# Two graph attention layers over neighbour lists, with residual and normalisation

A Trainium2 kernel in Tile, and a series of changes to it. Each change is traced through the code, then its result is given.

The kernel turns the adjacency matrix into neighbour lists of at most 40 entries, sorts the nodes by list length, and runs two attention layers over 22 blocks of nodes. Each layer gathers neighbour rows by indirect DMA into ring slots, scores them on the Vector engine, and sums the weighted rows by matmuls into PSUM in `lay.sums`. Generators such as `close`, `norm` and `turn` split a block's later work into steps, which the unit loop advances between the work of other blocks. Layer 0 writes its rows to `X1S` and scatters them to `T1`, and layer 1 gathers from `T1` and scatters to `out`. The dependency tracking derives the waits for data from the order of accesses in the code, and `flag` reports whether the lists fitted.

## The inputs

The reference program's inputs, by name, type and shape:

~~~text
x: float32 [2708, 1024]
adj: int32 [2708, 2708]
L0_gnn_Wf: float32 [1024, 1024]
L0_gnn_bf: float32 [1024]
L0_gnn_Wg: float32 [1024, 1024]
L0_gnn_bg: float32 [1024]
L0_gnn_W: float32 [1024, 1024]
L0_gnn_bW: float32 [1024]
L1_gnn_W: float32 [1024, 1024]
L1_gnn_a1: float32 [1024, 1]
L1_gnn_a2: float32 [1024, 1]
~~~

## The kernel

This version passes the check below. Parts that the changes do not touch are left out, as marked.

~~~python
from contextlib import ExitStack
import concourse.bass as bass
import concourse.tile as tile
from concourse import mybir
from concourse.masks import make_identity
from concourse._compat import with_exitstack
F32 = mybir.dt.float32
BF16 = mybir.dt.bfloat16
I32 = mybir.dt.int32
AF = mybir.ActivationFunctionType
ALU = mybir.AluOpType
AX = mybir.AxisListType
NEG = -9000000000000000.0
BIG = 3.4028234663852886e38
SLOPE = 0.2
EPS = 1e-5
def split_nodes(n):
    if n % 128 == 0:
        return [128] * (n // 128)
    nb = n // 128 + 1
    for k in range(nb):
        last = n - 128 * (nb - 1 - k) - 112 * k
        if 96 < last <= 128:
            return [128] * (nb - 1 - k) + [112] * k + [last]
    raise ValueError(n)
CAP = 40
NONE = 8192
SORTED = [10] + [7] * 4 + [6] * 13 + [5] * 30 + [4] * 28 + [3] * 9
BLOCKS = [
# ... lines 30 to 38 left out
GROUPS = [84]
# ... lines 40 to 42 left out
TILES = [SORTED[_g] for _g in GROUPS]
class InOrder:
    def __init__(self, tc, engine):
        self.tc, self.engine, self.last = tc, engine, None
    def __getattr__(self, name):
        op = getattr(self.engine, name)
        def run(*args, **kwargs):
            made = self.tc.keep_in_program_order(op(*args, **kwargs))
            if self.last is not None:
                self.tc.add_manual_dep(
                    made.ins, self.last,
                    mybir.DependencyInfo(mybir.DependencyClass.NoSync, mybir.DependencyReason.DATA),
                    reason="in order")
            self.last = made.ins.name
            return made
        return run
# ... lines 59 to 80 left out
def listed_path(ctx, tc, x, adj, Wf, bf, Wg, bg, W, bW, W1, a1, a2, out):
    nc = tc.nc
    P = 128
    N, D = x.shape
    KC = D // P
    H = D // 512
    TW = D + 4
    NB = (N + P - 1) // P
    nsize = [min(P, N - P * b) for b in range(NB)]
    NG = (N + 31) // 32
# ... lines 91 to 94 left out
    QT = CAP // 4
    Q = 4
# ... lines 97 to 101 left out
    const = ctx.enter_context(tc.tile_pool(name="const", bufs=1))
    small = ctx.enter_context(tc.tile_pool(name="small", bufs=3))
    dram = ctx.enter_context(tc.tile_pool(name="dram", bufs=1, space=bass.MemoryType.DRAM))
    ps_t = ctx.enter_context(tc.tile_pool(name="ps_t", bufs=2, space=bass.MemoryType.PSUM))
    ps_m = ctx.enter_context(tc.tile_pool(name="ps_m", bufs=2, space=bass.MemoryType.PSUM))
    ps_s = ctx.enter_context(tc.tile_pool(name="ps_s", bufs=1, space=bass.MemoryType.PSUM))
    LD = dram.tile([N * Q, QT], I32, name="LD")
    T1 = dram.tile([N, TW], F32, name="T1")
    X1S = dram.tile([N, D], F32, name="X1S")
    ident = const.tile([P, P], F32, name="ident")
    make_identity(nc, ident)
    ones = const.tile([P, 1], F32, name="ones")
    nc.gpsimd.memset(ones, 1.0)
    ones3 = const.tile([35, P], BF16, name="ones3")
    nc.gpsimd.memset(ones3, 1.0)
    stack = const.tile([P, 32], F32, name="stack")
    rep = const.tile([P, Q, 32], F32, name="rep")
    quad = const.tile([P, Q], F32, name="quad")
# ... lines 120 to 127 left out
    SL = const.tile([P, NG, QT], I32, name="SL")
    SL0 = const.tile([P, NSL0, QT], I32, name="SL0")
    ids = const.tile([P, NB], I32, name="ids")
    nc.gpsimd.memset(ids[:, 0:1], 0)
    idq = const.tile([P, NG], I32, name="idq")
    flag = const.tile([1, 1], I32, name="flag")
    bad = const.tile([P, 4], F32, name="bad")
    f1 = const.tile([P, NB], F32, name="f1")
    nc.gpsimd.memset(f1, 0.0)
    s0 = const.tile([P, 1], F32, name="s0")
    rows3 = const.tile([35, D], BF16, name="rows3")
    c3, b3 = rows3[0:3], rows3[32:35]
    scores = [const.tile([P, Q, QT], F32, name=f"scores{i}") for i in range(2)]
    for t in scores:
        nc.gpsimd.memset(t, 0.0)
    def gather(engine, dst, table, idx, rows=N):
        engine.indirect_dma_start(
            out=dst, out_offset=None, in_=table,
            in_offset=bass.IndirectOffsetOnAxis(ap=idx, axis=0), bounds_check=rows - 1, oob_is_err=False)
    wm = ctx.enter_context(tc.tile_pool(name="wm", bufs=1))
    M = wm.tile([P, KC, D], F32, name="M")
    rb = wm.tile([P, D], F32, name="rb")
    u1b = wm.tile([P, D], F32, name="u1b")
    u2b = wm.tile([P, D], F32, name="u2b")
    NSEG, SEG = 20, 136
    NCL = QT + 1
    with tc.tile_pool(name="pre", bufs=1) as pre:
        iota = pre.tile([P, N], F32, name="iota")
        nc.gpsimd.iota(iota, pattern=[[-1, N]], base=NONE, channel_multiplier=0,
                       allow_small_or_imprecise_dtypes=True)
        L = pre.tile([P, NB, CAP], F32, name="L")
        PL = pre.tile([P, NB, Q, QT], I32, name="PL")
        tot = pre.tile([P, NB], F32, name="tot")
        cnt = pre.tile([P, NB], F32, name="cnt")
        cls = pre.tile([P, NB], F32, name="cls")
# ... lines 163 to 165 left out
        none = pre.tile([P, 1], F32, name="none")
        nc.gpsimd.memset(none, float(NONE))
        def ramp(name, count, step, base, dtype=F32, part=0):
            t = pre.tile([P, count], dtype, name=name)
            nc.gpsimd.iota(t, pattern=[[step, count]], base=base, channel_multiplier=part,
                           allow_small_or_imprecise_dtypes=True)
            return t
# ... lines 173 to 175 left out
        highs = pre.tile([P, NG], F32, name="highs")
        rows512 = ramp("rows512", NB, 512, 0)
        part4 = ramp("part4", 1, 0, 0, part=4)
        lower = pre.tile([P, P], BF16, name="lower")
# ... lines 180 to 182 left out
        early = pre.tile([P, NB, NB], F32, name="early")
# ... lines 184 to 186 left out
        onesb = pre.tile([P, P], BF16, name="onesb")
        nc.gpsimd.memset(onesb, 1.0)
        qcol = pre.tile([P, 1], F32, name="qcol")
# ... lines 190 to 204 left out
        with tc.tile_pool(name="adjp", bufs=3) as adjp, tc.tile_pool(name="cands", bufs=2) as cands, \
                tc.tile_pool(name="wt", bufs=1) as wt, tc.tile_pool(name="stage", bufs=3) as stage:
            def row_parts(rest, dst):
                for i in range(3):
                    t = pre.tile([1, 512], BF16, name="part", bufs=2)
                    nc.gpsimd.tensor_copy(t, rest)
                    nc.gpsimd.dma_start(dst[i:i + 1], t)
                    if i < 2:
                        nxt = pre.tile([1, 512], F32, name="rest", bufs=3)
                        nc.gpsimd.tensor_tensor(nxt, rest, t, op=ALU.subtract)
                        rest = nxt
            WfT = wt.tile([P, KC, D], F32, name="WfT")
            half_tile = lambda: wt.tile([P, KC, 512], F32, name="halfT", bufs=2)
# ... lines 218 to 222 left out
            def load_weights(upto):
                while len(loaded) < min(upto, len(order)):
                    w, k = order[len(loaded)]
                    t = stage.tile([P, D], F32, name="rows")
                    act.dma_start(t, w[k * P:(k + 1) * P, :])
                    loaded.append(t)
            at = iter(range(len(order)))
            def turned(dst):
                n = next(at)
                load_weights(n + 3)
                t = loaded[n]
                for k0 in range(0, KC, 4):
                    pt = ps_t.tile([P, 4, P], F32, name="pt")
                    for i in range(4):
                        pe.transpose(pt[:, i, :], t[:, (k0 + i) * P:(k0 + i + 1) * P], ident)
                    act.copy(dst[:, k0:k0 + 4, :], pt)
            def weights():
                late = []
                def flush():
                    while late:
                        late.pop(0)()
                def m_product(k, h):
                    pm = ps_m.tile([P, H, 512], F32, name="pm")
                    for i in range(KC):
                        pe.matmul(pm[:, 0, :], WfT[:, i, k * P:(k + 1) * P], WgT[h][:, i, :],
                                  start=(i == 0), stop=(i == KC - 1))
                    late.append(lambda: act.copy(M[:, k, h * 512:(h + 1) * 512], pm[:, 0, :]))
                def c_product(h):
                    half = slice(h * 512, (h + 1) * 512)
                    pm = ps_m.tile([P, H, 512], F32, name="pm")
# ... lines 253 to 257 left out
                    def take():
                        crow = pre.tile([1, 512], F32, name="rest", bufs=3)
                        act.copy(crow, pm[0:1, 0, :])
                        act.copy(rb[64:128, half], pm[64:128, 0, :])
                        for q in range(2):
                            act.copy(rb[32 * q:32 * q + 32, half], pm[64 + 32 * q:96 + 32 * q, 0, :])
                        row_parts(crow, c3[:, half])
                    late.append(take)
                def u_product(h, wT):
                    half = slice(h * 512, (h + 1) * 512)
                    pm = ps_m.tile([P, H, 512], F32, name="pm")
# ... lines 269 to 272 left out
                    def take():
                        for j, u in enumerate((u1b, u2b)):
                            mine, other = 64 * j, 64 - 64 * j
                            act.copy(u[mine:mine + 64, half], pm[mine:mine + 64, 0, :])
                            for q in (0, 32):
                                act.copy(u[other + q:other + q + 32, half], pm[mine + q:mine + q + 32, 0, :])
                    late.append(take)
                four = pre.tile([32, P], F32, name="four")
                for i, v in enumerate((bg, bf, a1, a2)):
                    act.dma_start(four[8 * i:8 * i + 8], v.rearrange("(k p) -> k p" if i < 2 else "(k p) o -> k (p o)", p=P))
                cols = pre.tile([P, 4, KC], F32, name="cols")
# ... lines 284 to 287 left out
                pt = ps_t.tile([P, 4, P], F32, name="pt")
# ... lines 289 to 292 left out
                for k in range(KC):
# ... lines 294 to 298 left out
                    if k in (2, 5):
                        half = slice(k // 3 * 512, k // 3 * 512 + 512)
                        brow = pre.tile([1, 512], F32, name="rest", bufs=3)
# ... lines 302 to 306 left out
                t = pre.tile([P, KC], F32, name="bfbg")
                t1 = pre.tile([P, 1], F32, name="bfbg1")
                nc.vector.scalar_tensor_tensor(t, bfc, 1.0, bgc, op0=ALU.mult, op1=ALU.mult, accum_out=t1)
                pt = ps_t.tile([P, 4, P], F32, name="pt")
# ... lines 311 to 334 left out
            def lists(b):
                n = nsize[b]
                t = adjp.tile([P, N], I32, name="adj")
# ... lines 338 to 342 left out
                cand = cands.tile([P, NSEG, 8], F32, name="cand")
# ... lines 344 to 351 left out
                j2 = cands.tile([P, CAP], F32, name="j2")
                nc.vector.tensor_scalar(j2[:n], L[:n, b, :], 0.0, 0.0, op0=ALU.is_gt, op1=ALU.add,
                                        accum_out=cnt[:n, b:b + 1])
                j3 = cands.tile([P, QT], F32, name="j3")
                nc.vector.tensor_scalar(j3[:n], fours[:n], cnt[:n, b:b + 1], 0.0, op0=ALU.is_lt, op1=ALU.add,
                                        accum_out=cls[:n, b:b + 1])
            def keep_lists(b):
                n = nsize[b]
                act.activation(PL[:n, b], L[:n, b].rearrange("p (t q) -> p q t", q=Q), AF.Relu,
                                     scale=-1.0, bias=none[:n])
                act.dma_start(LD.rearrange("(n q) t -> n (q t)", q=Q)[b * P:b * P + n, :],
                                    PL[:n, b].rearrange("p q t -> p (q t)"))
# ... lines 364 to 376 left out
        eq = pre.tile([P, NB, NCL], F32, name="eq")
        gt = pre.tile([P, NB, NCL], F32, name="gt")
        nc.vector.tensor_tensor(eq, bc(cls, 2, [P, NB, NCL]), bc(classes, 1, [P, NB, NCL]), op=ALU.is_equal)
        nc.vector.tensor_tensor(gt, bc(cls, 2, [P, NB, NCL]), bc(classes, 1, [P, NB, NCL]), op=ALU.is_gt)
        sumb = pre.tile([P, 2, NCL], BF16, name="sumb")
# ... lines 382 to 384 left out
        pt = ps_t.tile([P, 4, P], F32, name="pt")
        pe.matmul(pt[:, 0, :NCL], lower, sumb[:, 0, :], start=True, stop=False)
        pe.matmul(pt[:, 0, :NCL], onesb, sumb[:, 1, :], start=False, stop=True)
        same = pre.tile([P, NB, NB], F32, name="same")
        nc.vector.tensor_tensor(same, bc(cls, 2, [P, NB, NB]), bc(cls, 1, [P, NB, NB]), op=ALU.is_equal)
        nc.vector.tensor_mul(same, same, early)
        rank = pre.tile([P, 2, NB], F32, name="rank")
# ... lines 392 to 394 left out
        ranki = pre.tile([P, NB], I32, name="ranki")
        nc.vector.tensor_add(ranki, rank[:, 0, :], rank[:, 1, :])
        hl = pre.tile([P, 2, NB], I32, name="hl")
        nc.vector.tensor_scalar(hl[:, 0, :], ranki, 5, None, op0=ALU.logical_shift_right)
        nc.vector.tensor_scalar(hl[:, 1, :], ranki, 31, None, op0=ALU.bitwise_and)
        hlf = pre.tile([P, 2, NB], F32, name="hlf")
        nc.vector.tensor_copy(hlf, hl)
        low = pre.tile([P, NB, 32], F32, name="low")
        nc.vector.tensor_tensor(low, bc(hlf[:, 1, :], 2, [P, NB, 32]), bc(lows, 1, [P, NB, 32]), op=ALU.is_equal)
        low4 = pre.tile([P, NB, 2, 32], BF16, name="low4")
        act.activation(low4[:, :, 0, :], low, AF.Copy, scale=part4)
        nc.vector.tensor_tensor(low4[:, :, 1, :], low, bc(rows512, 2, [P, NB, 32]), op=ALU.mult)
        hot = pre.tile([P, NB, NG], BF16, name="hot")
# ... lines 408 to 411 left out
        pt = ps_t.tile([P, 4, P], F32, name="pt")
# ... lines 413 to 416 left out
        at64 = pre.tile([64, NG], F32, name="at64")
        nc.vector.tensor_copy(at64, pt[:64, 0, :NG])
        pt = ps_t.tile([P, 4, P], F32, name="pt")
# ... lines 420 to 426 left out
        t = pre.tile([P, NB], F32, name="badt")
        nc.vector.scalar_tensor_tensor(t, tot, 1.0, cnt, op0=ALU.mult, op1=ALU.not_equal, accum_out=bad[:, 1:2])
        t = pre.tile([P, NB], F32, name="badu")
        nc.vector.tensor_scalar(t, cnt, 0.0, 0.0, op0=ALU.is_equal, op1=ALU.add, accum_out=bad[:, 2:3])
        t = pre.tile([P, NB], F32, name="badv")
        nc.vector.tensor_scalar(t, L[:, :, 0], float(NONE), 0.0, op0=ALU.is_gt, op1=ALU.add,
                                accum_out=bad[:, 3:4])
    def turn(rows, n, dst, halves=False):
        pts = []
        for k0 in range(0, KC, 4):
            pt = ps_t.tile([P, 4, P], F32, name="pt")
# ... lines 438 to 448 left out
    def product(n, xT, w, row=None):
        pm = ps_m.tile([P, H, 512], F32, name="pm")
        for h in range(H):
            c = slice(h * 512, (h + 1) * 512)
            if row is not None:
                pe.matmul(pm[:n, h, :], ones3[row:row + 3, :n], rows3[row:row + 3, c], start=True, stop=False)
            for k in range(KC):
                pe.matmul(pm[:n, h, :], xT[:, k, :n], w[:, k, c],
                          start=(row is None and k == 0), stop=(k == KC - 1))
        return pm
    def split_product(xT, w, parts, row=None):
        pm = ps_m.tile([P, H, 512], F32, name="pm")
        for h in range(H):
            c = slice(h * 512, (h + 1) * 512)
            if row is not None:
                pe.matmul(pm[:32, h, :], ones3[row:row + 3, :32], rows3[row:row + 3, c], start=True, stop=False)
            for k in range(KC // Q):
                for p in range(Q):
                    i = p * KC // Q + k
                    pe.matmul(pm[32 * p:32 * p + 32, h, :], xT[:, i, :32], w[:, i, c],
                              start=(k == 0 and (row is None or p > 0)), stop=(k + 1 == KC // Q))
        act.copy(parts, flat(pm))
        yield
        pm = ps_m.tile([P, H, 512], F32, name="pm")
        for h in range(H):
            pe.matmul(pm[:, h, :], rep, parts[:, h * 512:(h + 1) * 512], start=True, stop=True)
        return pm
    def whole(steps):
        while True:
            try:
                next(steps)
            except StopIteration as end:
                return end.value
    flat = lambda pm: pm.rearrange("p h d -> p (h d)")
    def scatter(table, idx, src):
        pool.indirect_dma_start(
            out=table, out_offset=bass.IndirectOffsetOnAxis(ap=idx, axis=0), in_=src,
            in_offset=None, bounds_check=N - 1, oob_is_err=False)
    def norm(z, n, made=None):
        st = small.tile([P, H, 6], F32, name="bst")
        mv = small.tile([P, 2], F32, name="mv")
        for h in range(H):
            if made is not None:
                made(h)
            dve.bn_stats(st[:n, h, :], z[:n, h * 512:(h + 1) * 512])
        dve.bn_aggr(mv[:n], st[:n])
        var, r, t = (small.tile([P, 1], F32, name=s) for s in ("var", "rstd", "newton"))
        dve.tensor_scalar(var[:n], mv[:n, 1:2], EPS, None, op0=ALU.add)
        ri, ti = r.bitcast(I32), t.bitcast(I32)
        dve.tensor_scalar(ti[:n], var.bitcast(I32)[:n], 1, None, op0=ALU.logical_shift_right)
        dve.tensor_scalar(ri[:n], ti[:n], -1.0, float(0x5F3759DF), op0=ALU.mult, op1=ALU.add)
        for _ in range(3):
            dve.tensor_scalar(t[:n], var[:n], r[:n], r[:n], op0=ALU.mult, op1=ALU.mult)
            dve.tensor_scalar(t[:n], t[:n], -0.5, 1.5, op0=ALU.mult, op1=ALU.add)
            dve.tensor_scalar(r[:n], r[:n], t[:n], None, op0=ALU.mult)
        sh = small.tile([P, 1], F32, name="sh")
        dve.tensor_scalar(sh[:n], mv[:n, 0:1], r[:n], -1.0, op0=ALU.mult, op1=ALU.mult)
        yield
        act.activation(z[:n, :D], z[:n, :D], AF.Identity, bias=sh[:n], scale=r[:n])
    MOST = max(sum(TILES[g] for g in gs) for gs in groups)
    class Unit:
        pass
    def cut(most, turns, order):
        units, at = [], 0
        for i, b in enumerate(order):
            u = Unit()
            u.b, u.gs, u.at = b, groups[b], at
            u.G, u.T, u.n = len(u.gs), max(TILES[g] for g in u.gs), nrows[b]
            u.tiles = [(k, g, t) for k, g in enumerate(u.gs) for t in range(TILES[g])]
            u.col = {(k, t): m for m, (k, g, t) in enumerate(u.tiles)}
            u.tiles.sort(key=lambda m: (m[0] // turns, m[2]))
# ... lines 520 to 522 left out
            units.append(u)
        return units
    class Layer:
        def __init__(self, units, rings, width, table, stp):
            self.units, self.table, self.width, self.stp = units, table, width, stp
            self.slots = [(t, i) for t in rings for i in range(t.shape[1])]
            self.count = len(self.slots)
            self.order = [(u, g, t) for u in units for _, g, t in u.tiles]
            assert self.count <= sum(TILES[:NSL0])
            self.next, self.free, self.most = 0, set(), len(self.order)
        def rows(self, m):
            t, k = self.slots[m % self.count]
            return t[:, k, :self.width]
        def gathers(self):
            while self.next < min(self.most, len(self.order)) and (self.next < self.count or self.next - self.count in self.free):
                u, g, t = self.order[self.next]
                idx = SL[:, g, t:t + 1] if self.next >= self.count else SL0[:, g, t:t + 1]
                gather(pool, self.rows(self.next), self.table, idx)
                self.next += 1
        def soft(self, u):
            sc, shape = u.sc, [P, u.G, u.T]
            mq = small.tile([P, Q], F32, name="mq")
            dve.tensor_reduce(mq[:, :u.G], sc, AX.X, ALU.max)
            m4 = small.tile([32, Q, Q], F32, name="m4")
            for q in range(Q):
                dve.tensor_copy(m4[:, :u.G, q], mq[32 * q:32 * q + 32, :u.G])
            m1 = small.tile([32, Q], F32, name="m1")
# ... lines 550 to 554 left out
            u.st = self.stp.tile([P, MOST, 32], F32, name="st")
# ... lines 556 to 565 left out
            u.rs = small.tile([P, Q], F32, name="rs")
            dve.tensor_reduce(u.rs[:, :u.G], sc, AX.X, ALU.add)
        def sums(self, u, po, hooks, y):
            pt = ps_t.tile([P, 4, P], F32, name="pt")
            place = lambda k, h: 32 * ((k + 2 * h) % 4)
            for h in range(H):
                for k in range(u.G):
                    j = place(k, h)
                    pe.matmul(pt[j:j + 32, 0, h:h + 1], stack, u.rs[:, k:k + 1], start=True, stop=True)
            ri = small.tile([P, H], F32, name="ri")
            spans = [(slice(0, P), slice(0, H))] if u.G == 4 else \
                [(slice(j, j + 32), slice(h, h + 1)) for h in range(H) for j in (place(0, h),)]
            for rows, h in spans:
                dve.reciprocal(ri[rows, h], pt[rows, 0, h])
            index = {(k, t): m for m, (k, g, t) in enumerate(u.tiles)}
            queues = []
            for c in range(4):
                two = [(k, h) for h, k in enumerate((c, (c + 2) % 4)) if k < u.G]
                queues.append([(k, h, t) for t in range(u.T) for k, h in two if t < TILES[u.gs[k]]])
            done, halves = 0, {}
            while any(queues):
                now = [q.pop(0) for q in queues if q]
                for k, h, t in now:
                    j = place(k, h)
                    pe.matmul(po[j:j + 32, h, :], u.st[:, u.col[k, t], :],
                              self.rows(u.at + index[k, t])[:, h * 512:(h + 1) * 512],
                              start=(t == 0), stop=(t == TILES[u.gs[k]] - 1))
                for k, h, t in now:
                    halves[k, t] = halves.get((k, t), 0) + 1
                    if halves[k, t] == H:
                        self.free.add(u.at + index[k, t])
                        self.gathers()
                        for f in hooks.get(done, []):
                            f()
                        done += 1
            for k, fs in sorted(hooks.items()):
                if k >= done:
                    for f in fs:
                        f()
            for h in range(H):
                rows = slice(0, P) if u.G == 4 else slice(place(0, h), place(0, h) + 32)
                c = slice(h * 512, (h + 1) * 512)
                act.activation(y[rows, c], po[rows, h, :], AF.Copy, scale=ri[rows, h:h + 1])
    def masked(u):
        o = small.tile([P, Q, QT], F32, name="off")[:, :u.G, :u.T]
        dve.tensor_scalar(o, SL[:, u.gs[0]:u.gs[0] + u.G, :u.T], float(N), -1e30, op0=ALU.is_ge, op1=ALU.mult)
        return o
    def load_lists(b):
        for g in groups[b]:
            gather(pool, SL[:, g, :], LD[:, :], idq[:, g:g + 1], N * Q)
    def spread(v, n, name):
        qd = small.tile([P, Q], F32, name=name)
        dve.tensor_scalar(qd[:n], quad[:n], v, None, op0=ALU.mult)
        return qd
    ring = ctx.enter_context(tc.tile_pool(name="ring", bufs=1)).tile([P, R0, TW], F32, name="ring")
    with ExitStack() as s0s:
        new_pool = lambda name, bufs: s0s.enter_context(tc.tile_pool(name=name, bufs=bufs))
        Wt = new_pool("w0", 1).tile([P, KC, D], F32, name="Wt")
        tp, frp = new_pool("tp", 2), new_pool("frp", Q)
        stp, xp, yp, jp = (new_pool(n, 1) for n in ("stp0", "xp", "yp", "jp0"))
        zs = new_pool("zp", 1).tile([P, TW], F32, name="z")
# ... lines 627 to 630 left out
        def load_x(b):
            xb[b] = xp.tile([P, D], F32, name="xb") if b > 0 else zs[:, :D]
            gather(pool, xb[b][:nrows[b]], x, ids[:nrows[b], b:b + 1])
        def dot(a, v, n, col):
            j = jp.tile([P, D], BF16, name="j")
            dve.scalar_tensor_tensor(j[:n], a, 1.0, v[:n], op0=ALU.mult, op1=ALU.mult, accum_out=col)
        def q_dot(b):
            n = nrows[b]
            qs = small.tile([P, 1], F32, name="qs")
            dot(xb[b][:n], rb, n, qs[:n])
            qd[b] = spread(qs[:n], n, "qd")
        def q_spread(b):
            n = nrows[b]
            pt = ps_t.tile([P, 4, P], F32, name="pt")
            pe.matmul(pt[:, 0, :Q], rep[:n], qd.pop(b)[:n], start=True, stop=True)
            yield
            q[b] = small.tile([P, Q], F32, name="q")
            dve.tensor_scalar(q[b], pt[:, 0, :Q], s0, None, op0=ALU.add)
        def x_turn(b):
            xTs[b] = tp.tile([P, KC, P], F32, name="xT")
            for _ in turn(xb[b], nrows[b], xTs[b]):
                pass
        def f_product(b):
            F[b] = product(nrows[b], xTs.pop(b), M, 0)
        def f_small():
            pm = whole(split_product(xTs.pop(0), M, yp.tile([P, D], F32, name="y"), 0))
            Fr[0, 0] = zs[:, :D]
            act.copy(Fr[0, 0], flat(pm))
        def replicate(b, k):
            Fr[b, k] = frp.tile([P, D], F32, name="Fr")
            for p in range(Q):
                act.copy(Fr[b, k][32 * p:32 * p + 32, :], flat(F[b])[32 * k:32 * k + 32, :])
        def dots(u, lo, hi):
            for m in range(lo, hi):
                k, g, t = u.tiles[m]
                dot(lay.rows(u.at + m), Fr[u.b, k], P, u.sc[:, k, t:t + 1])
        def soft(u):
            dve.tensor_tensor(u.sc, u.sc, q[u.b][:, :u.G].unsqueeze(2).to_broadcast([P, u.G, u.T]), op=ALU.add)
            dve.scalar_tensor_tensor(u.sc, u.sc, 0.0, masked(u), op0=ALU.max, op1=ALU.add)
            lay.soft(u)
        def load_residual(b):
            z = zs if b + 1 < NB else lay.slots[lay.next % lay.count]
            Z[b] = zs if b + 1 < NB else z[0][:, z[1], :]
            gather(pool, Z[b][:nrows[b], :D], x, ids[:nrows[b], b:b + 1])
        def close(b):
            n, m, z = nrows[b], valid[b], Z.pop(b)
            pm = Wp.pop(b)
            def add(h):
                c = slice(h * 512, (h + 1) * 512)
                dve.tensor_add(z[:n, c], pm[:n, h, :], z[:n, c])
            if b + 1 < NB:
                dve.tensor_add(z[:n, :D], flat(pm)[:n], z[:n, :D])
            steps = norm(z, n, None if b + 1 < NB else add)
            next(steps)
            yield
            for _ in steps:
                pass
            sp.dma_start(X1S[start[b]:start[b] + m, :], z[:m, :D])
            yield
            dot(z[:n, :D], u2b, n, z[:n, D:D + 1])
            dot(z[:n, :D], u1b, n, f1[:n, b:b + 1])
            yield
            if z is not zs:
                pool.memset(z[:, D + 1:], 0.0)
            scatter(T1[:, :], ids[:m, b:b + 1], z[:m])
        def first_gathers(g0, g1):
            dve.tensor_scalar(SL0[:, g0:g1], SL[:, g0:g1, :], float(N - 1), None, op0=ALU.min)
            lay.gathers()
        load_x(1)
# ... lines 700 to 714 left out
        f_product(1)
        pool.memset(zs[:, D:], 0.0)
        load_lists(3)
        next(spread0)
        for steps in (spread1, spread0):
            for _ in steps:
                pass
        for k in range(Q):
            Fr[1, k] = frp.tile([P, D], F32, name="Fr")
        for h in range(H):
            c = slice(h * 512, (h + 1) * 512)
            for k in range(Q):
                take = dve.tensor_copy if h > 0 and k == 1 else act.copy
                for p in range(Q):
                    take(Fr[1, k][32 * p:32 * p + 32, c], F[1][32 * k:32 * k + 32, h, :])
        f_small()
        x_turn(2)
        f_product(2)
        act.dma_start(Wt, W.rearrange("(k p) d -> p k d", p=P))
        dots(units[0], 0, len(units[0].tiles))
        lay.most = len(lay.order)
        first_gathers(5, NSL0)
        soft(units[0])
        closing, loaded = iter(()), None
        for k, u in enumerate(units):
            nxt = units[k + 1] if k + 1 < len(units) else None
            b = u.b
            back = seq[k - 1] if k > 0 else None
            ahead = seq[k + 2] if k + 2 < NB else None
            first = k == 0
            po = ps_s.tile([P, H, 512], F32, name="po")
            y[b] = yp.tile([P, D], F32, name="y")
            if back is not None:
                for _ in yTs[back][1]:
                    pass
            reps = list(range(len(nxt.gs))) if nxt is not None and not first else []
            for r in reps[:1]:
                replicate(nxt.b, r)
            next(closing, None)
            if loaded is not None:
                q_dot(loaded)
                loaded = None
            next(closing, None)
            for r in reps[1:3]:
                replicate(nxt.b, r)
            if nxt is None:
                for _ in closing:
                    pass
                load_residual(back)
                Wp[back] = product(P, yTs.pop(back)[0], Wt, 32)
            lay.sums(u, po, {12: [lambda s=closing: [None for _ in s]]}, y[b])
            closing = iter(())
            if ahead is not None and not first:
                x_turn(ahead)
            if k + 3 < NB and not first:
                loaded = seq[k + 3]
                load_x(loaded)
            if back is not None and nxt is not None:
                load_residual(back)
                if back > 0:
                    Wp[back] = product(P, yTs.pop(back)[0], Wt, 32)
                else:
                    Wp[back] = whole(split_product(yTs.pop(back)[0], Wt, frp.tile([P, D], F32, name="Fr"), 32))
            spreading = iter(())
            if ahead is not None and not first:
                spreading = q_spread(ahead)
                next(spreading)
            for r in reps[3:]:
                replicate(nxt.b, r)
            if ahead is not None and not first:
                f_product(ahead)
            if ahead == NB - 1:
                sp.dma_start(M, W1.rearrange("(k p) d -> p k d", p=P))
            yT = tp.tile([P, KC, P], F32, name="xT")
            steps = turn(y[b], nrows[b], yT, halves=True)
            next(steps)
            yTs[b] = yT, steps
            if k + 4 < NB:
                load_lists(seq[k + 4])
            if nxt is not None:
                dots(nxt, 0, len(nxt.tiles))
            for _ in spreading:
                pass
            if nxt is not None:
                soft(nxt)
            if first:
                q_dot(ahead)
                for _ in q_spread(ahead):
                    pass
                loaded = seq[k + 3]
                load_x(loaded)
            if back is not None:
                closing = close(back)
                next(closing)
        b = NB - 1
        load_residual(b)
# ... lines 811 to 817 left out
    with ExitStack() as s1s:
        new_pool = lambda name, bufs: s1s.enter_context(tc.tile_pool(name=name, bufs=bufs))
        tp, yp, zp, ovp = (new_pool(n, 1) for n in ("tp1", "yp1", "zp1", "ovp"))
        stp = new_pool("stp1", 2)
        x1 = [rb, u1b]
        z1 = [u2b, zp.tile([P, D], F32, name="z1")]
        more = new_pool("ring1", 1).tile([P, R1 - R0, TW], F32, name="more")
        units = cut(R1, Q, range(NB))
        lay = Layer(units, [ring, more], TW, T1[:, :], stp)
        prod, yTs, y = {}, {}, {}
        fq = ovp.tile([P, NB, Q], F32, name="fq")
        f1q = ovp.tile([P, NB, Q], F32, name="f1q")
        dve.tensor_tensor(fq, f1.unsqueeze(2).to_broadcast([P, NB, Q]), quad.unsqueeze(1).to_broadcast([P, NB, Q]),
                          op=ALU.mult)
        pt = ps_t.tile([P, 4, P], F32, name="pt")
        pe.matmul(pt[:, 0, :Q * NB], rep, fq.rearrange("p b q -> p (b q)"), start=True, stop=True)
        dve.tensor_copy(f1q.rearrange("p b q -> p (b q)"), pt[:, 0, :Q * NB])
        def scores1(u):
            for k, g in enumerate(u.gs):
                at = [lay.slots[(u.at + m) % lay.count] for m, tile in enumerate(u.tiles) if tile[0] == k]
                t0 = 0
                while t0 < len(at):
                    t, s = at[t0]
                    step = at[t0 + 1][1] - s if t0 + 1 < len(at) and at[t0 + 1][0] is t else 0
                    c = 1
                    while step > 0 and t0 + c < len(at) and at[t0 + c][0] is t and at[t0 + c][1] == s + c * step:
                        c += 1
                    dve.tensor_scalar(u.sc[:, k, t0:t0 + c], t[:, s:s + (c - 1) * step + 1:max(step, 1), D],
                                      f1q[:, u.b, k:k + 1], None, op0=ALU.add)
                    t0 += c
            dve.scalar_tensor_tensor(u.sc, u.sc, SLOPE, u.sc, op0=ALU.mult, op1=ALU.max)
            dve.tensor_add(u.sc, u.sc, masked(u))
            lay.soft(u)
        def close1(b):
            m, xt, z = valid[b], x1[b % 2], z1[b % 2]
            sp.dma_start(xt[:m], X1S[start[b]:start[b] + m, :])
            pm = prod.pop(b)
            def add(h):
                c = slice(h * 512, (h + 1) * 512)
                dve.scalar_tensor_tensor(z[:m, c], pm[:m, h, :], 0.0, xt[:m, c], op0=ALU.max, op1=ALU.add)
            if b + 1 < NB:
                dve.scalar_tensor_tensor(z[:m], flat(pm)[:m], 0.0, xt[:m], op0=ALU.max, op1=ALU.add)
            for _ in norm(z, m, None if b + 1 < NB else add):
                pass
            yield
            scatter(out, ids[:m, b:b + 1], z[:m])
        over = ovp.tile([P, NG, QT], F32, name="over")
        def mark_over(b):
            for g in groups[b]:
                if g == 0:
                    for q in range(Q):
                        pool.memset(over[32 * q:32 * q + valid[0], 0, TILES[0]:], 1.0)
                elif TILES[g] < QT:
                    pool.memset(over[:, g, TILES[g]:], 1.0)
        def count_over():
            dve.scalar_tensor_tensor(over, SL, float(N), over, op0=ALU.is_lt, op1=ALU.mult)
            dve.tensor_reduce(bad[:, 0:1], over, AX.XY, ALU.add)
            dve.tensor_reduce(bad[:, 0:1], bad, AX.X, ALU.add)
            pt = ps_t.tile([P, 4, P], F32, name="pt")
            pe.matmul(pt[0:1, 0, 0:1], bad[:, 0:1], ones, start=True, stop=True)
            act.copy(flag, pt[0:1, 0, 0:1])
        lay.gathers()
        pool.memset(over, 0.0)
        scores1(units[0])
        closing = iter(())
        waiting = []
        for k, u in enumerate(units):
            nxt = units[k + 1] if k + 1 < len(units) else None
            b = u.b
            back = b - 1 if b > 0 else None
            po = ps_s.tile([P, H, 512], F32, name="po")
            y[b] = yp.tile([P, D], F32, name="y1")
            if back is not None:
                for _ in yTs[back][1]:
                    pass
            if k == NB // 2 + 1:
                count_over()
            lay.sums(u, po, {6: [lambda s=closing: [None for _ in s]]}, y[b])
            closing = iter(())
            if back is not None:
                if back > 0:
                    prod[back] = product(P, yTs.pop(back)[0], M)
                else:
                    prod[back] = whole(split_product(yTs.pop(back)[0], M, z1[1]))
            yT = tp.tile([P, KC, P], F32, name="yT")
            steps = turn(y.pop(b), nrows[b], yT, halves=True)
            next(steps)
            yTs[b] = yT, steps
            if waiting:
                closing = close1(waiting.pop())
                next(closing)
            if back is not None:
                waiting.append(back)
            if nxt is not None:
                scores1(nxt)
            for i in (2 * k, 2 * k + 1):
                if i < NB:
                    mark_over(i)
            if k + 2 == NB:
                unfit = nc.values_load(flag[0:1, 0:1])
        for _ in closing:
            pass
        b = NB - 1
        for _ in yTs[b][1]:
            pass
        prod[b] = product(nrows[b], yTs.pop(b)[0], M)
        for b in waiting + [b]:
            for _ in close1(b):
                pass
    return unfit
@with_exitstack
# ... lines 929 to 943 left out
):
    nc = tc.nc
    P = 128
    N, D = x.shape
    KC = D // P
    H = D // 512
    size = split_nodes(N)
    NB = len(size)
    off = [sum(size[:i]) for i in range(NB)]
    groups = []
    for i in range(NB):
        if groups and len(groups[-1]) < 4 and size[groups[-1][0]] >= size[i] and (
                size[groups[-1][0]] == size[i] or i == NB - 1):
            groups[-1].append(i)
        else:
            groups.append([i])
    NG = len(groups)
    gw = [sum(size[i] for i in g) for g in groups]
    goff = [off[g[0]] for g in groups]
    const = ctx.enter_context(tc.tile_pool(name="const", bufs=1))
    small = ctx.enter_context(tc.tile_pool(name="small", bufs=2))
    dram = ctx.enter_context(tc.tile_pool(name="dram", bufs=1, space=bass.MemoryType.DRAM))
    ps_m = ctx.enter_context(tc.tile_pool(name="ps_m", bufs=2, space=bass.MemoryType.PSUM))
    ps_t = ctx.enter_context(tc.tile_pool(name="ps_t", bufs=2, space=bass.MemoryType.PSUM))
    ps_o = ctx.enter_context(tc.tile_pool(name="ps_o", bufs=2, space=bass.MemoryType.PSUM))
    fts = dram.tile([NB * P, D], F32, name="fts")
    x1s = dram.tile([N, D], F32, name="x1s")
    V = const.tile([P, NB, D], F32, name="V")
    VT = V.rearrange("p b (k n) -> p b k n", k=KC)
    G = const.tile([P, KC * N], F32, name="G")
    gT = G.rearrange("p (k n) -> p k n", k=KC)
    ident = const.tile([P, P], F32, name="ident")
    make_identity(nc, ident)
    eps = const.tile([P, 1], F32, name="eps")
    nc.vector.memset(eps, EPS)
    bft = const.tile([P, KC], F32, name="bft")
    bgt = const.tile([P, KC], F32, name="bgt")
    f1 = const.tile([P, NB], F32, name="f1")
    f2 = const.tile([P, NB], F32, name="f2")
    turn = [0]
    def evac(dst, src):
        turn[0] += 1
        if turn[0] % 2:
            nc.vector.tensor_copy(dst, src)
        else:
            nc.scalar.copy(dst, src)
    def transpose_rows(rows, n, dst):
        for k0 in range(0, KC, 4):
            pt = ps_t.tile([P, 4, P], F32, name="pt")
            for k in range(4):
                nc.tensor.transpose(pt[:, k, :n], rows[:n, (k0 + k) * P:(k0 + k + 1) * P], ident[:n, :n])
            evac(dst[:, k0:k0 + 4, :n], pt[:, :, :n])
    with tc.tile_pool(name="wring", bufs=8) as wring, tc.tile_pool(name="bwp", bufs=1) as bwp:
# ... lines 997 to 999 left out
        NXS = (KC * N - xs0) // D
        def load_x(i):
            xs = G[:, xs0 + (i % NXS) * D:xs0 + (i % NXS + 1) * D]
            nc.sync.dma_start(xs[:size[i]], x[off[i]:off[i] + size[i], :])
            return xs
        def x_group(g):
            rows = [load_x(i) for i in groups[g]]
            for i, r in zip(groups[g], rows):
                transpose_rows(r, size[i], VT[:, i])
        def f_group(g):
# ... lines 1010 to 1013 left out
            for o in range(KC):
                pm = ps_m.tile([P, 512], F32, name="pm")
# ... lines 1016 to 1031 left out
        bw2 = bwp.tile([H, 512], F32, name="bw2")
# ... lines 1033 to 1040 left out
        for o in range(KC):
            t = wring.tile([P, KC, P], F32, tag="w", name="wg")
# ... lines 1043 to 1045 left out
        for o in range(KC):
            for g in range(NG):
                ib, w = groups[g], size[groups[g][0]]
                nb = len(ib)
                pm = ps_m.tile([P, 512], F32, name="pm")
# ... lines 1051 to 1055 left out
            t = wring.tile([P, D], F32, tag="w", name="ww")
            nc.sync.dma_start(t, W[o * P:(o + 1) * P, :])
            ww.append(t)
        for i in range(NB):
            n = size[i]
            po = ps_o.tile([P, H, 512], F32, name="po")
# ... lines 1062 to 1069 left out
    att = ctx.enter_context(tc.tile_pool(name="att", bufs=2))
    S, NM, RS = {}, {}, {}
    def mask_chunk(i, g):
        n, s = size[i], S[i][:size[i], goff[g]:goff[g] + gw[g]]
        ad = ADJ[i, g][:n, :gw[g]]
        m = ad.bitcast(F32)
        nc.vector.tensor_scalar(m, ad, 0.0, BIG, op0=ALU.is_gt, op1=ALU.mult)
        nc.vector.scalar_tensor_tensor(s, m, NEG, s, op0=ALU.add, op1=ALU.min)
    ADJ = {}
    def load_adj(i, g):
        t = att.tile([P, 512], I32, name="adj")
        nc.sync.dma_start(t[:size[i], :gw[g]], adj[off[i]:off[i] + size[i], goff[g]:goff[g] + gw[g]])
        ADJ[i, g] = t
    def soft(i):
        n = size[i]
        NM[i] = small.tile([P, 1], F32, name="nm")
        RS[i] = small.tile([P, 1], F32, name="rs")
        nc.vector.tensor_reduce(NM[i][:n], S[i][:n], AX.X, ALU.max, negate=True)
        nc.scalar.activation(S[i][:n], S[i][:n], AF.Exp, bias=NM[i][:n], accum_out=RS[i][:n])
    def attend(i, hooks):
        n = size[i]
        po = ps_o.tile([P, H, 512], F32, name="po")
        def turn_group(q):
            pt = ps_t.tile([P, 4, P], F32, name="pt")
            for b, j in enumerate(groups[q]):
                nc.tensor.transpose(pt[:size[j], b, :n], S[i][:n, off[j]:off[j] + size[j]], ident[:n, :n])
            st = att.tile([P, 4, P], F32, name="sT")
# ... lines 1097 to 1114 left out
    def finish(i, po, xt, zt, res, dst, relu):
# ... lines 1116 to 1118 left out
        ri = small.tile([P, 1], F32, name="ri")
        nc.vector.reciprocal(ri[:n], RS[i][:n])
        st = small.tile([P, H, 6], F32, name="bst")
        mv = small.tile([P, 2], F32, name="mv")
# ... lines 1123 to 1132 left out
        sd = small.tile([P, 1], F32, name="sd")
# ... lines 1134 to 1137 left out
    def scores0(i):
        n = size[i]
        fT = att.tile([P, KC, P], F32, name="fT", bufs=1)
        nc.sync.dma_start(fT[:, :, :n], fts[i * P:(i + 1) * P, :].rearrange("p (k n) -> p k n", k=KC)[:, :, :n])
        S[i] = att.tile([P, N], F32, name="S")
        for g in range(NG):
            load_adj(i, g)
            pm = ps_m.tile([P, 512], F32, name="pm")
# ... lines 1146 to 1176 left out
    def x1_block(i):
        r = rot[i % 4]
        nc.sync.dma_start(r[:size[i]], x1s[off[i]:off[i] + size[i], :])
        transpose_rows(r, size[i], xT1[i % 2])
    x1_block(0)
    for i in range(NB):
# ... lines 1183 to 1185 left out
        po = ps_o.tile([P, H, 512], F32, name="po")
# ... lines 1187 to 1195 left out
        pt = ps_t.tile([P, 4, P], F32, name="pt")
        nc.tensor.transpose(pt[:, 0, :n], f2[:n, i:i + 1].to_broadcast([n, P]), ident[:n, :n])
        evac(f2b[:, off[i]:off[i] + n], pt[:, 0, :n])
    def score1(i, g):
        n = size[i]
        if g == 0:
            S[i] = att.tile([P, N], F32, name="S")
        load_adj(i, g)
        s = S[i][:n, goff[g]:goff[g] + gw[g]]
        nc.scalar.activation(s, f2b[:n, goff[g]:goff[g] + gw[g]], AF.Identity, bias=f1[:n, i:i + 1])
        nc.vector.scalar_tensor_tensor(s, s, SLOPE, s, op0=ALU.mult, op1=ALU.max)
        mask_chunk(i, g)
# ... lines 1208 to 1218 left out
_INS = ['x', 'adj', 'L0_gnn_Wf', 'L0_gnn_bf', 'L0_gnn_Wg', 'L0_gnn_bg', 'L0_gnn_W', 'L0_gnn_bW',
        'L1_gnn_W', 'L1_gnn_a1', 'L1_gnn_a2']
_OUTS = [((2708, 1024), 'float32')]
def kernel(**inputs):
# ... lines 1223 to 1229 left out
    for name in _INS:
        a = _np.ascontiguousarray(inputs[name])
        arrays[f"in_{name}_dram"] = a
        args.append(nc.dram_tensor(f"in_{name}_dram", a.shape, _mybir.dt.from_np(a.dtype), kind="ExternalInput").ap())
    for i, (shape, dtype) in enumerate(_OUTS):
        dt = _mybir.dt.from_np(_np.dtype(dtype))
        args.append(nc.dram_tensor(f"out_{i}_dram", shape, dt, kind="ExternalOutput").ap())
# ... lines 1237 to 1242 left out
~~~

## The check

Each version is built for the chip and then run in the instruction-level simulator with its race detector on. The run must end, and the outputs must be finite and agree with the reference within bounds. A version can fail by a data race (a PSUM bank conflict among them), a semaphore race, a deadlock, NaN or inf, wrong values, a read of memory that it has not written, or a refusal by the build. The simulator fills memory that was never written with NaN and refuses most reads of bytes that still belong to an earlier tile. Tile gives a tile its slot at its first write; tiles of one tag take their slots in the order in which the code first writes them, while other ready work may be reordered; a deadlock over slots is found when the kernel is built.

## Change 1, to the kernel above

~~~diff
--- before.py
+++ after.py
@@ -910,11 +910,6 @@
                 waiting.append(back)
             if nxt is not None:
                 scores1(nxt)
-            for i in (2 * k, 2 * k + 1):
-                if i < NB:
-                    mark_over(i)
-            if k + 2 == NB:
-                unfit = nc.values_load(flag[0:1, 0:1])
         for _ in closing:
             pass
         b = NB - 1
@@ -924,7 +919,20 @@
         for b in waiting + [b]:
             for _ in close1(b):
                 pass
-    return unfit
+        over = ovp.tile([P, NG, QT], F32, name="over")
+        pool.memset(over, 0.0)
+        for g in range(1, NG):
+            if TILES[g] < QT:
+                pool.memset(over[:, g, TILES[g]:], 1.0)
+        for q in range(Q):
+            pool.memset(over[32 * q:32 * q + valid[0], 0, TILES[0]:], 1.0)
+        dve.scalar_tensor_tensor(over, SL, float(N), over, op0=ALU.is_lt, op1=ALU.mult)
+        dve.tensor_reduce(bad[:, 0:1], over, AX.XY, ALU.add)
+        dve.tensor_reduce(bad[:, 0:1], bad, AX.X, ALU.add)
+        pt = ps_t.tile([P, 4, P], F32, name="pt")
+        pe.matmul(pt[0:1, 0, 0:1], bad[:, 0:1], ones, start=True, stop=True)
+        act.copy(flag, pt[0:1, 0, 0:1])
+    return nc.values_load(flag[0:1, 0:1])
 @with_exitstack
 def general_path(
     ctx: ExitStack,
~~~

The change takes the marking of `over` and the load of `flag` out of the layer 1 loop and does the marking, counting and load at the end with a second `over` tile, leaving the earlier `count_over` call. Two things are to be checked: whether the second `over` can take the slot in `ovp`, and whether the final `flag` depends only on the later count.

`ovp` has one buffer and both tiles are named `over`, so they share one slot. The first tile is touched by `pool.memset(over, 0.0)` and, on trip 12 of the 22, by the `dve.scalar_tensor_tensor` and `dve.tensor_reduce` of `count_over`. With `mark_over` uncalled nothing else uses it. The second tile is first written by the new memset, behind the loop and behind both last `close1` calls. The first tile's users wait on nothing of the second, so the slot passes on.

The early call writes `flag` and column 0 of `bad`. At the end `dve.tensor_reduce(bad[:, 0:1], over, AX.XY, ALU.add)` overwrites column 0 before the next reduce sums all four columns, and no count writes columns 1 to 3. The last `act.copy` overwrites the single element of `flag`, and `nc.values_load` now follows it. The new `pt` stands behind `for _ in yTs[b][1]` of block `NB - 1`, so every `turn` has run out and none keeps a `ps_t` slot. Only the later count reaches the load.

Verdict: it passes the check.

Result: the version passed the check.

## Change 2, to the kernel above

~~~diff
--- before.py
+++ after.py
@@ -757,11 +757,6 @@
             next(closing, None)
             for r in reps[1:3]:
                 replicate(nxt.b, r)
-            if nxt is None:
-                for _ in closing:
-                    pass
-                load_residual(back)
-                Wp[back] = product(P, yTs.pop(back)[0], Wt, 32)
             lay.sums(u, po, {12: [lambda s=closing: [None for _ in s]]}, y[b])
             closing = iter(())
             if ahead is not None and not first:
@@ -769,7 +764,7 @@
             if k + 3 < NB and not first:
                 loaded = seq[k + 3]
                 load_x(loaded)
-            if back is not None and nxt is not None:
+            if back is not None:
                 load_residual(back)
                 if back > 0:
                     Wp[back] = product(P, yTs.pop(back)[0], Wt, 32)
~~~

The change drops the last unit's early drain of `closing`, its `load_residual(back)` and its product, and lets the shared code after `lay.sums` do that work. Two things are to be checked: whether the hook in `lay.sums` finishes every use of `zs` by `closing` before the gather refills it, and whether `yTs[back]` is consumed before the new `yT` needs its slot in `tp`.

Trip 20 ends with `closing = close(back)` and one `next(closing)`. In trip 21 the two `next(closing, None)` calls carry it past the write to `X1S` and past both dots, so only the `scatter` out of `zs` remains. `lay.sums` runs that step when `done` reaches 12, or in its final loop under `if k >= done`. Either way the scatter is issued inside `lay.sums`, ahead of the gather in `load_residual(back)`. The gather overwrites what the scatter reads, so it waits for it, and the scattered rows are the block's own.

`tp` has two buffers for the name `xT`, which `yT` also uses. On trip 21 `ahead` is `None`, so `x_turn` adds no tile and only the previous trip's `yT` is live. The loop over `yTs[back][1]` completes it, and `product(P, yTs.pop(back)[0], Wt, 32)` reads it before `yT = tp.tile(...)` is reached. One slot is free for the new tile. `close(back)` still pops `Wp[back]` at the end of the trip.

Verdict: it passes the check.

Result: the version passed the check.

## Change 3, to the kernel above

~~~diff
--- before.py
+++ after.py
@@ -758,8 +758,6 @@
             for r in reps[1:3]:
                 replicate(nxt.b, r)
             if nxt is None:
-                for _ in closing:
-                    pass
                 load_residual(back)
                 Wp[back] = product(P, yTs.pop(back)[0], Wt, 32)
             lay.sums(u, po, {12: [lambda s=closing: [None for _ in s]]}, y[b])
~~~

The change removes the loop that runs `closing` to its end before the last unit's `load_residual(back)`, leaving the rest of `closing` to the hook in `lay.sums`. Two things are to be checked: whether the rows that `closing` scatters to `T1` are still those of its own block, and whether no step of `closing` still needs `zs` when `load_residual` gathers into it.

Trip 20 ends with `closing = close(back)` and one `next(closing)`, with `z` being `zs` for block `seq[19]`. In trip 21 the first `next(closing, None)` normalises `zs` and sends it to `X1S`, and the second runs the two dots, the first of which puts the score into column `D`. What remains is `scatter(T1[:, :], ids[:m, b:b + 1], z[:m])`. That step is now left to the hook in `lay.sums`, so the rows it sends depend on what reaches `zs` before it.

`load_residual(back)` comes first. Only block `NB - 1`, closed after the loop, takes a ring slot for its residual, so this gather writes `zs[:, :D]` with rows of `x` for block `seq[20]`. It waits for the earlier `X1S` and dot reads, but the scatter stands later in the code and is ordered behind the gather. The scatter therefore writes 1,024 raw input columns of block `seq[20]`, with the score of `seq[19]`, into the `T1` rows of `seq[19]`. Every access is ordered and written, so nothing races, and layer 1 sums foreign features into its outputs.

Verdict: it gives wrong values.

Result: the version gave wrong values.

~~~text
output 0 (2708, 1024): relative error 7.505e-02 (under 2e-2 is asked for); farthest at (1792, 946): -1.2361825704574585 for 1.1726100444793701
~~~
